# Factorization machine kernel in raw Bass: x loading, 32x32 block transposes, the augmented weight matrix, the accumulated product and the final combine

A Trainium2 kernel in raw Bass, reviewed for correctness before it was run.

## The reference

~~~python
import numpy as np
import jax
import jax.numpy as jnp
def _softmax(x, axis=-1):
    return jax.nn.softmax(x, axis=axis)
def _gelu(x):
    return jax.nn.gelu(x, approximate=True)
def _silu(x):
    return jax.nn.silu(x)
def _sigmoid(x):
    return jax.nn.sigmoid(x)
def _layernorm(x, axis=-1, eps=1e-05):
    m = jnp.mean(x, axis=axis, keepdims=True)
    v = jnp.var(x, axis=axis, keepdims=True)
    return (x - m) / jnp.sqrt(v + eps)
def _scatter_add(tgt, idx, src, axis=0):
    return tgt.at[idx].add(src)
def _segment_sum(src, seg, n):
    return jax.ops.segment_sum(src, seg, n)
kernel_name = 'mk_rec_standalone_d1_rec_r8_546657'
def setup_inputs(seed: int=0):
    np.random.seed(seed)
    _w = jnp.asarray
    def _rec_inputs():
        import jax
        import jax.numpy as jnp
        _rk = jax.random.key(seed)
        r_x = jax.random.randint(jax.random.fold_in(_rk, 1), (512, 6250), 0, 2, jnp.int32)
        return r_x
    r_x = _rec_inputs()
    def _L0_rec_setup():
        import jax, jax.numpy as jnp
        import numpy as np
        B, VOCAB, F = (512, 6250, 64)
        key = jax.random.key(seed)
        k1, k2 = jax.random.split(key, 2)
        x = jax.random.randint(k1, (B, VOCAB), 0, 2, dtype=jnp.int32)
        V = jax.random.normal(k2, (VOCAB, F), dtype=jnp.float32) * 0.05
        bias = jnp.zeros((VOCAB, 1), dtype=jnp.float32)
        g_bias = jnp.zeros((), dtype=jnp.float32)
        return {'x': x, 'V': V, 'bias': bias, 'g_bias': g_bias}
    _L0_rec_all = _L0_rec_setup()
    _L0_rec_in = {k: v for k, v in _L0_rec_all.items() if k in ('V', 'bias', 'g_bias')}
    del _L0_rec_all
    return {'r_x': r_x, 'L0_rec_V': _L0_rec_in['V'], 'L0_rec_bias': _L0_rec_in['bias'], 'L0_rec_g_bias': _L0_rec_in['g_bias']}
def reference(r_x, L0_rec_V, L0_rec_bias, L0_rec_g_bias):
    import jax
    import jax.numpy as jnp
    def _L0_rec_ref(x, V, bias, g_bias):
        import jax, jax.numpy as jnp
        import numpy as np
        B, VOCAB, F = (512, 6250, 64)
        xf = x.astype(V.dtype)
        xv = xf @ V
        sum_sq = jnp.sum(xv * xv, axis=-1)
        sq_sum = xf @ jnp.sum(V * V, axis=-1)
        second_order = 0.5 * (sum_sq - sq_sum)
        linear = g_bias + xf @ bias
        return linear + second_order[:, None]
    y = _L0_rec_ref(r_x, L0_rec_V, L0_rec_bias, L0_rec_g_bias)
    return y
_drawn_inputs = setup_inputs
def setup_inputs(seed=0):
    import zlib
    import numpy as np
    out = dict(_drawn_inputs(seed))
    spreads = {'L0_rec_bias': (0.0, 0.1)}
    factors = {}
    for name, (base, spread) in spreads.items():
        noise = np.random.default_rng([zlib.crc32(name.encode()), seed]).standard_normal(out[name].shape)
        drawn = base * np.exp(spread * noise) if base else spread * noise
        out[name] = jnp.asarray(drawn.astype(out[name].dtype))
    for name, factor in factors.items():
        out[name] = (out[name] * factor).astype(out[name].dtype)
    return out
~~~

## The kernel

A first version; none has passed the check yet.

The kernel computes the factorization machine output for 512 rows over a vocabulary of 6250. Each group of 32 partitions takes its own stretch of the vocabulary; x is loaded row-wise, turned in 32x32 blocks on VectorE and cast to fp32 on ScalarE. V is extended by a 65th column, `bias - 0.5*sum(V*V)`, so one accumulated matmul chain of 49 chunks yields both the factor sums and the linear and square terms. A second small matmul adds 0.5 times the squared sums to that row, and VectorE adds `g_bias` while restoring batch order.

~~~python
import concourse.bass as bass
from concourse import mybir
from contextlib import ExitStack
def factorization_machine(nc, x, V, bias, g_bias, out):
    fp32 = mybir.dt.float32
    i32 = mybir.dt.int32
    ALU = mybir.AluOpType
    ACT = mybir.ActivationFunctionType
    AX = mybir.AxisListType
    B, K = x.shape
    F = V.shape[1]
    P = 128
    S = 32
    NQ = P // S
    G = B // S
    NC = -(-K // P)
    Q = NC * S
    OVER = NQ * Q - K
    START = [i * Q for i in range(NQ - 1)] + [K - Q]
    JS = [7] * 6 + [4, 3]
    NT = len(JS)
    C0 = [sum(JS[:t]) for t in range(NT)]
    assert sum(JS) == NC and OVER < JS[0] * S
    E = F + 1
    ctx = ExitStack()
    with ctx:
        def sb(name, shape, dt):
            return ctx.enter_context(nc.sbuf_tensor(name, shape, dt))
        def sem(name):
            return ctx.enter_context(nc.semaphore(name))
        x_in = [sb(f"x_in{t}", [P, G, JS[t] * S], i32) for t in range(NT)]
        x_turned = [sb(f"x_turned{n}", [P, max(JS), B], i32) for n in range(2)]
        x_float = [sb(f"x_float{n}", [P, max(JS), B], fp32) for n in range(2)]
        v_in = sb("v_in", [P, NC, F], fp32)
        bias_in = sb("bias_in", [P, NC], fp32)
        v_sq = sb("v_sq", [P, NC, F], fp32)
        v_sum = sb("v_sum", [P, NC], fp32)
        weights = sb("weights", [P, NC, E], fp32)
        g_sb = sb("g_sb", [1, 1], fp32)
        squares = sb("squares", [E, B], fp32)
        combine = sb("combine", [E, 1], fp32)
        y_row = sb("y_row", [1, B], fp32)
        xv = ctx.enter_context(nc.psum_tensor("xv", [P, B], fp32))
        y_ps = ctx.enter_context(nc.psum_tensor("y_ps", [P, B], fp32))
        x_landed = [sem(f"x_landed{t}") for t in range(NT)]
        v_landed = [sem(f"v_landed{n}") for n in range(2)]
        g_landed = sem("g_landed")
        turned = sem("turned")
        floated = sem("floated")
        multiplied = sem("multiplied")
        squared = sem("squared")
        summed = sem("summed")
        weighed = sem("weighed")
        copied = sem("copied")
        const_set = sem("const_set")
        sq_done = sem("sq_done")
        y_done = sem("y_done")
        row_done = sem("row_done")
        out_done = sem("out_done")
        PARTS = [(0, C0[1]), (C0[1], NC)]
        def rows_of(i, t, src):
            lo = START[i] + C0[t] * S
            return src[lo:lo + JS[t] * S, :].rearrange("(c j) f -> c (j f)", c=S)
        block = ctx.enter_context(nc.Block())
        @block.sync
        def _(sp):
            for t in range(NT):
                for i in range(NQ):
                    lo = START[i] + C0[t] * S
                    sp.dma_start(x_in[t][S * i:S * i + S, :, :],
                                 x[:, lo:lo + JS[t] * S].rearrange("(r g) l -> r g l", g=G)
                                 ).then_inc(x_landed[t], 16)
            sp.wait_ge(row_done, 1)
            sp.dma_start(out.rearrange("b o -> o b"), y_row[:, :]).then_inc(out_done, 16)
            sp.wait_ge(out_done, 16)
        @block.scalar
        def _(act):
            for t in range(NT):
                for i in range(NQ):
                    act.dma_start(v_in[S * i:S * i + S, C0[t]:C0[t] + JS[t], :].rearrange("c j f -> c (j f)"),
                                  rows_of(i, t, V)).then_inc(v_landed[min(t, 1)], 16)
                    act.dma_start(bias_in[S * i:S * i + S, C0[t]:C0[t] + JS[t]],
                                  rows_of(i, t, bias)).then_inc(v_landed[min(t, 1)], 16)
            act.dma_start(g_sb[:, :], g_bias.rearrange("(a b) -> a b", b=1)).then_inc(g_landed, 16)
            for n, (a, b) in enumerate(PARTS):
                parts = 1 if n == 0 else NT - 1
                act.wait_ge(v_landed[n], 32 * NQ * parts)
                nc.scalar.activation(v_sq[:, a:b, :], v_in[:, a:b, :], ACT.Square).then_inc(squared, 1)
                nc.scalar.copy(weights[:, a:b, 0:F], v_in[:, a:b, :]).then_inc(copied, 1)
                for t in ([0] if n == 0 else range(1, NT)):
                    act.wait_ge(turned, t + 1)
                    if t >= 2:
                        act.wait_ge(multiplied, t - 1)
                    nc.scalar.copy(x_float[t % 2][:, 0:JS[t], :], x_turned[t % 2][:, 0:JS[t], :]).then_inc(floated, 1)
            act.wait_ge(multiplied, NT)
            nc.scalar.activation(squares[0:F, :], xv[0:F, :], ACT.Square).then_inc(sq_done, 1)
            nc.scalar.copy(squares[F:E, :], xv[F:E, :]).then_inc(sq_done, 1)
        @block.vector
        def _(dve):
            nc.vector.memset(combine[0:F, :], 0.5).then_inc(const_set, 1)
            nc.vector.memset(combine[F:E, :], 1.0).then_inc(const_set, 1)
            def weigh(n):
                a, b = PARTS[n]
                dve.wait_ge(squared, n + 1)
                nc.vector.tensor_reduce(v_sum[:, a:b], v_sq[:, a:b, :], AX.X, ALU.add).then_inc(summed, 1)
                dve.wait_ge(summed, n + 1)
                nc.vector.scalar_tensor_tensor(weights[:, a:b, F], v_sum[:, a:b], -0.5, bias_in[:, a:b],
                                               op0=ALU.mult, op1=ALU.add).then_inc(weighed, 1)
                if n == 0:
                    dve.wait_ge(copied, 1)
                    dve.wait_ge(weighed, 1)
                    full, rest = divmod(OVER, JS[0])
                    q3 = S * (NQ - 1)
                    nc.vector.memset(weights[q3:q3 + full, 0:JS[0], :], 0.0).then_inc(weighed, 1)
                    dve.wait_ge(weighed, 2)
                    nc.vector.memset(weights[q3:q3 + full + 1, 0:rest, :], 0.0).then_inc(weighed, 1)
            for t in range(NT):
                dve.wait_ge(x_landed[t], 16 * NQ)
                if t >= 2:
                    dve.wait_ge(floated, t - 1)
                nc.vector.transpose(x_turned[t % 2][:, 0:JS[t], :].rearrange("p j (g r) -> p j g r", g=G),
                                    x_in[t][:, :, :].rearrange("p g (c j) -> p j g c", j=JS[t])
                                    ).then_inc(turned, 1)
                if t < 2:
                    weigh(t)
            dve.wait_ge(y_done, 1)
            dve.wait_ge(g_landed, 16)
            nc.vector.tensor_scalar_add(y_row[0:1, :].rearrange("o (r g) -> o g r", g=G),
                                        y_ps[0:1, :].rearrange("o (g r) -> o g r", g=G),
                                        g_sb[0:1, 0:1]).then_inc(row_done, 1)
        @block.tensor
        def _(pe):
            for t in range(NT):
                if t < 2:
                    pe.wait_ge(copied, t + 1)
                    pe.wait_ge(weighed, 3 + t)
                pe.wait_ge(floated, t + 1)
                for j in range(JS[t]):
                    c = C0[t] + j
                    last = nc.tensor.matmul(xv[0:E, :], weights[:, c, :], x_float[t % 2][:, j, :],
                                            start=(c == 0), stop=(c == NC - 1))
                last.then_inc(multiplied, 1)
            pe.wait_ge(sq_done, 2)
            pe.wait_ge(const_set, 2)
            nc.tensor.matmul(y_ps[0:1, :], combine[:, :], squares[:, :], start=True, stop=True).then_inc(y_done, 1)
_INS = ['r_x', 'L0_rec_V', 'L0_rec_bias', 'L0_rec_g_bias']
_OUTS = [((512, 1), 'float32')]
def kernel(**inputs):
    import numpy as _np
    import concourse.bacc as _bacc
    from concourse import mybir as _mybir
    from concourse.bass_utils import run_bass_kernel_spmd as _run
    nc = _bacc.Bacc("TRN2", target_bir_lowering=False, num_devices=1)
    arrays, args = {}, []
    for name in _INS:
        a = _np.ascontiguousarray(inputs[name])
        arrays[f"in_{name}_dram"] = a
        args.append(nc.dram_tensor(f"in_{name}_dram", a.shape, _mybir.dt.from_np(a.dtype), kind="ExternalInput").ap())
    for i, (shape, dtype) in enumerate(_OUTS):
        dt = _mybir.dt.from_np(_np.dtype(dtype))
        args.append(nc.dram_tensor(f"out_{i}_dram", shape, dt, kind="ExternalOutput").ap())
    factorization_machine(nc, *args)
    r = _run(nc, [arrays], core_ids=[0])
    got = tuple(r.results[0][f"out_{i}_dram"] for i in range(len(_OUTS)))
    return got[0]
~~~

## The check

The check is the build for the chip, then a run in the instruction-level simulator with its race detector on. The run must end, and the outputs must be finite and agree with the reference within bounds. The ways it can end:

A. it passes
B. a data race: two accesses to the same memory (SBUF, PSUM or DRAM) that nothing orders, a PSUM bank conflict among them
C. a semaphore race: a wait that different increments can meet, or an increment or clear that is not ordered with a wait and can change what the wait sees
D. deadlock or hang: instructions wait on each other for ever, whether the build finds the cycle, the simulator stops, or the run times out
E. NaN or inf turns up in an output or on the way
F. wrong values: finite, but they differ from the reference by more than the check allows
G. a read of memory that was never written or still holds another tile's data, or an access out of bounds
H. the build refuses the kernel: no space, an operand or instruction that the hardware rules do not allow, or a check of the builder such as low-precision accumulation
I. the chip stops the program with an error

## The review, before the run

**Vocabulary split.** `NC` is 49, `Q` is 1568 and `START` is [0, 1568, 3136, 4682]. The last stretch ends at exactly 6250, so no read leaves x, V or bias. Rows 4682..4703 occur twice (`OVER` = 22).
- `divmod(22, 7)` gives full = 3, rest = 1. The memsets clear partitions 96..98 for j 0..6 and partitions 96..99 for j 0. Together these are the 22 repeated rows, column F included.
- They follow `dve.wait_ge(copied, 1)`, `dve.wait_ge(weighed, 1)` and, for the overlapping second memset, `dve.wait_ge(weighed, 2)`. All three writers of that area are ordered.

**Layout.** `x_in[t][32i+r, g, c*JS+j]` holds x[16r+g, lo+c*JS+j].
- The transpose views put 32 innermost on both sides, so block by block `x_turned[32i+c, j, 32g+r]` receives that value.
- `rows_of` places V row lo+c*JS+j at partition 32i+c, chunk C0[t]+j, so the contraction indices agree.
- The output view `"o (r g) -> o g r"` undoes the batch permutation.

**Semaphore counts.**
- `x_landed[t]`: 4 DMAs, 64, awaited as `16 * NQ`.
- `v_landed[0]`: 8 DMAs, 128. `v_landed[1]`: 56 DMAs, 896. Both are awaited at their full totals, so no partial completion can satisfy them.
- `weighed`: 1 (column F, part 0), 2 and 3 (memsets), 4 (part 1). PE waits for 3 and 4.
- `copied`, `squared` and `summed` reach 2, `sq_done` and `const_set` reach 2, `multiplied` reaches 8. Each compute semaphore has one incrementing engine.

**Buffer reuse.**
- `x_turned[t % 2]`: VectorE waits `floated >= t - 1`, which is the cast of t-2.
- `x_float[t % 2]`: ScalarE waits `multiplied >= t - 1`, attached to the last matmul of t-2. Matmuls complete in order, so the earlier reads are covered.
- `x_in`, `v_in` and `v_sq` are never reused.

**Cross-engine reads.** `bias_in` is read by VectorE after `squared`, which ScalarE raises only after waiting on `v_landed[n]`; that semaphore includes the bias DMAs. The `v_sum` read after write on VectorE has `dve.wait_ge(summed, n + 1)`. `squares`, `combine`, `g_sb` and `y_row` each have their wait.

**Deadlock.** ScalarE part 1 needs all of V, which depends on nothing else. Transposes 0 and 1 need no cast. Transpose 2 needs cast 0, and cast 2 needs product 0, which needs part 0 of the weights and cast 0. No cycle appears.

**PSUM.** `xv` and `y_ps` are [128, 512] fp32, one bank each. `start` is set only at c = 0. ScalarE reads `xv` after all eight groups, and the last matmul writes the other bank after `sq_done`.

**Space.** x_in 100352, x_turned and x_float 57344, the V, square and weight buffers 37828, the rest about 4500: 200020 bytes per partition. This is above 192 KiB. The Trainium skill's SBUF page gives about 208 KiB usable on trn2, so it fits with roughly 12 KiB left.

**Operands.** Start partitions are 0, 64 and 96. Both SBUF inputs of `scalar_tensor_tensor` start at partition 0. The 0-d `g_bias` becomes shape (1,) through `ascontiguousarray`. No DMA casts, and the int32 to fp32 cast is on ScalarE with values 0 and 1.

**Uninitialised reads.** All 128 partitions of `x_in` and `v_in` are loaded. Weight columns 0..63 and 64 are both written, and all 65 rows of `squares` are written.

**Numerics.** Everything is fp32. The two terms near 250 that cancel leave ample accuracy.

**Least trusted place.** The int32 `nc.vector.transpose` uses three free dimensions and a strided input, so its legality and block order rest on the builder. Second is the concurrent writing of `weights[:, a:b, 0:F]` by ScalarE and `weights[:, a:b, F]` by VectorE. The bytes are disjoint but interleaved, which is safe if overlap is judged by exact pattern.

Chances: A 0.73, B 0.06, C 0.03, D 0.02, E 0.01, F 0.04, G 0.02, H 0.08, I 0.01.

Forecast: A

## The result

The version passed the check.

## Why

No earlier try and no run with a part left out is shown. The single pass shows that the whole holds; the reasons below come from counting in the code. Each consequence of a slip is not run.

**The repeated vocabulary rows.** `START = [i * Q for i in range(NQ - 1)] + [K - Q]` gives 0, 1568, 3136 and 4682, so every read ends by row 6250. A fourth start of 4704 would have read up to 6272, past x and V. The price is that rows 4682..4703 appear in two partition groups. They are local rows 0..21 of the last group, with row c*7+j at partition 96+c, chunk j. The two memsets clear partitions 96..98 for all seven chunks and partitions 96..99 for chunk 0, which is exactly those 22 rows. Without them these rows would be added twice, in both the factor sums and the extra column.

**Who writes the weights.** ScalarE copies columns 0..63 and VectorE writes column 64, then zeros. `dve.wait_ge(copied, 1)` keeps the copy from landing after the zeros. `dve.wait_ge(weighed, 1)` does the same for column 64, and `dve.wait_ge(weighed, 2)` orders the two overlapping memsets. TensorE starts on `pe.wait_ge(weighed, 3 + t)`: 3 means both memsets are done, 4 means part 1 of column 64 is done. Waiting for 1 at the first trip would have let it read weights before they were zeroed.

**Shared DMA semaphores.** `v_landed[1]` collects 56 transfers, 896 in all, and `32 * NQ * parts` with parts = 7 is 896. `v_landed[0]` collects 128 and is awaited at 128. Because each wait asks for the full total, no mix of partial completions can meet it. The Trainium skill's page on DMA bandwidth and descriptors warns that in-flight DMAs on one semaphore can fill a smaller count.

**Double buffers.** Before transpose t, `dve.wait_ge(floated, t - 1)` means cast t-2 has read `x_turned[t % 2]`. Before cast t, `act.wait_ge(multiplied, t - 1)` means the last matmul of group t-2 has finished with `x_float[t % 2]`. Asking for one less in either place would free the buffer one use too early.

**No cycle.** ScalarE's square and copy of part 1 come after cast 0 and wait only for DMAs. VectorE's `weigh(1)` comes after transpose 1 and waits for that square. Cast 2 waits for product 0, which needs only part 0 of the weights and cast 0.

**Layout.** x row 16r+g lands at partition r, slot g of a group and leaves the transpose at column 32g+r. The last VectorE instruction maps that column back to 16r+g through its `"o (r g) -> o g r"` view. V uses the same c*JS+j order through `rows_of`.

**Accumulation.** `start=(c == 0)` and `stop=(c == NC - 1)` make one chain in `xv`, which fills one bank; `y_ps` fills another.

**Not settled.** The order of `copied` and the column-64 write is not fixed by any wait. Their bytes are disjoint, and the pass shows that the detector accepted the pair. Likewise, the pass alone shows that the int32 block transpose with three free dimensions is accepted and gives the order described.

## On a chip

The pass leaves open whether VectorE on the chip transposes int32 blocks in the same order through this strided three-dimensional view. The Trainium skill's VectorE page describes 32x32 block transposes but shows no measurement of this form. No chip run is shown.

## The review in hindsight

The forecast was right. Two steps decided it. The first worked out the 22 repeated rows and matched them to the exact partitions and chunks of the two memsets. The second compared waits with the counts they stand for, above all 128 and 896 for `v_landed` and 1 to 4 for `weighed`. The deadlock paragraph followed a path that could have closed a circle, from transpose 2 through cast 2 to product 0; it did not mention that transpose 2 also stands behind `weigh(1)`.

One place stayed conditional. The review called the interleaved writes to `weights` "safe if overlap is judged by exact pattern". The code shows that the bytes are disjoint: the ranges `0:F` and index `F` never share an element. How the detector judges such a pair could not be read from the code, so keeping some chance for a race was reasonable.

The same holds for the int32 transpose, which the review named as least trusted. Reading could confirm the index mapping of its two views, but not the block order or the builder's acceptance.

## What to carry to other kernels

When a vocabulary is padded by letting the last stretch overlap its neighbour, list the repeated rows and match them one by one to the partitions and chunks that are zeroed, then check that the zeroing comes after every other writer and before the first reader. When several DMAs in flight together share one semaphore, check that the wait asks for their full total. For two-deep buffers, write out which earlier use each wait count stands for, at the first trip that waits.
